# A change to a kernel

A Trainium2 kernel in Tile for eight cores. Each change is traced through the code before it is run; then its result is given, and at the end why.

## The inputs

From the reference program:

~~~python
kernel_name = 'mk_perceiver_d1_seqx_r4_843d24'
~~~

The reference program's inputs, by name, type and shape, before any split over the cores:

~~~text
x: bfloat16 [32, 64, 256]
ctx_768: bfloat16 [32, 1601, 192]
L0_xattn_Wq: bfloat16 [256, 1024]
L0_xattn_Wkv: bfloat16 [192, 2048]
L0_xattn_Wproj: bfloat16 [1024, 256]
L0_xattn_bproj: bfloat16 [256]
L0_attn_W_in: bfloat16 [1024, 256]
L0_attn_conv_w: bfloat16 [512, 4]
L0_attn_conv_b: bfloat16 [512]
L0_attn_W_xproj: bfloat16 [33, 512]
L0_attn_A_log: bfloat16 [16]
L0_attn_D_param: bfloat16 [512]
L0_attn_W_out: bfloat16 [256, 512]
L0_ffn_gW1: bfloat16 [256, 256]
L0_ffn_gb1: bfloat16 [256]
L0_ffn_gW2: bfloat16 [8, 256]
L0_ffn_gb2: bfloat16 [8]
L0_ffn_eW1: bfloat16 [8, 1024, 256]
L0_ffn_eb1: bfloat16 [8, 1024]
L0_ffn_eW2: bfloat16 [8, 256, 1024]
L0_ffn_eb2: bfloat16 [8, 256]
~~~

## The kernel

This version passes the check below.

~~~python
import concourse.bass as bass
from concourse import mybir
F32 = mybir.dt.float32
BF = mybir.dt.bfloat16
ACT = mybir.ActivationFunctionType
OP = mybir.AluOpType
AX = mybir.AxisListType
ENG = mybir.EngineType
CORES = [list(range(8))]
SHARD = ("core_a", "core_b", "hbm")
def input_shard_spec():
    return {
        "x": (SHARD, None, None),
        "ctx_768": (SHARD, None, None),
        "L0_ffn_eW1": (SHARD, None, None),
        "L0_ffn_eW2": (SHARD, None, None),
    }
def kernel(tc, ins, outs):
    nc = tc.nc
    out = outs[0]
    x_in, ctx_in = ins["x"], ins["ctx_768"]
    with (
        tc.sbuf_pool(name="const", bufs=1) as const,
        tc.sbuf_pool(name="data", bufs=1) as data,
        tc.sbuf_pool(name="work", bufs=2) as work,
        tc.sbuf_pool(name="ptp", bufs=4) as ptp,
        tc.sbuf_pool(name="w1", bufs=1) as w1,
        tc.psum_pool(name="ps", bufs=2) as ps_s,
        tc.psum_pool(name="po", bufs=1) as ps_o,
        tc.psum_pool(name="pm", bufs=2) as ps_m,
        tc.manual_schedule(engines={ENG.PE}),
    ):
        nc.scalar.preload_act_table_set("natural_log_exp_and_others")
        def sbig():
            return ps_s.tile([128, 2, 512], F32, name="s")
        def sm(shape, dt=F32):
            return ps_m.tile(shape, dt, name="m")
        wkv = ins["L0_xattn_Wkv"]
        xt = data.tile([128, 2, 256], BF, name="xt")
        nc.sync.dma_start(out=xt[:], in_=x_in.rearrange("(pr b) i c -> (b i) pr c", pr=2))
        wkv_lo = const.tile([128, 2048], BF, name="wkv_lo")
        wkv_hi = const.tile([64, 2048], BF, name="wkv_hi")
        nc.scalar.dma_start(out=wkv_lo[:, 0:1024], in_=wkv[0:128, 0:1024])
        nc.sync.dma_start(out=wkv_hi[:, 0:1024], in_=wkv[128:192, 0:1024])
        wq = w1.tile([128, 2, 1024], BF, name="wq", tag="u2")
        nc.scalar.dma_start(out=wq[:], in_=ins["L0_xattn_Wq"].rearrange("(k p) n -> p k n", p=128))
        ident = const.tile([128, 128], BF, name="ident")
        nc.gpsimd.memset(ident[:], 0.0)
        nc.gpsimd.affine_select(
            out=ident[:], in_=ident[:], compare_op=OP.not_equal, fill=1.0, base=0,
            pattern=[[-1, 128]], channel_multiplier=1,
        )
        neghalf = const.tile([128, 1], F32, name="neghalf")
        nc.gpsimd.memset(neghalf[:], -0.5)
        ctx = []
        for b in range(4):
            t = data.tile([128, 13, 194], BF, name=f"ctx{b}")
            nc.gpsimd.memset(t[:, :, 192:194], 1.0)
            src = ctx_in[b, 0:1536, :].rearrange("(p t) c -> p t c", t=12)
            step = 4 if b == 0 else 12
            for t0 in range(0, 12, step):
                nc.sync.dma_start(out=t[:, t0:t0 + step, 0:192], in_=src[:, t0:t0 + step, :])
            nc.sync.dma_start(out=t[0:65, 12, 0:192], in_=ctx_in[b, 1536:1601, :])
            ctx.append(t)
            if b == 0:
                nc.sync.dma_start(out=wkv_lo[:, 1024:2048], in_=wkv[0:128, 1024:2048])
                nc.sync.dma_start(out=wkv_hi[:, 1024:2048], in_=wkv[128:192, 1024:2048])
        def load(shape, nm, src, eng=nc.sync, dt=BF, pool=const, **kw):
            t = pool.tile(shape, dt, name=nm, **kw)
            eng.dma_start(out=t[:], in_=src)
            return t
        wproj = load([128, 8, 256], "wproj", ins["L0_xattn_Wproj"].rearrange("(k p) n -> p k n", p=128))
        bproj = load([1, 256], "bproj", ins["L0_xattn_bproj"].rearrange("(o n) -> o n", o=1))
        convw = load([128, 4, 4], "convw", ins["L0_attn_conv_w"].rearrange("(m p) k -> p m k", p=128))
        convb = load([1, 512], "convb", ins["L0_attn_conv_b"].rearrange("(o n) -> o n", o=1))
        wxp = load([33, 512], "wxp", ins["L0_attn_W_xproj"][:, :])
        alog = load([16, 1], "alog", ins["L0_attn_A_log"].rearrange("(s o) -> s o", o=1))
        dpar = load([128, 4], "dpar", ins["L0_attn_D_param"].rearrange("(m p) -> p m", p=128))
        wout = load([128, 2, 512], "wout", ins["L0_attn_W_out"].rearrange("(t p) d -> p t d", p=128))
        gw1 = load([128, 2, 256], "gw1", ins["L0_ffn_gW1"].rearrange("(t p) i -> p t i", p=128))
        gb1 = load([128, 2], "gb1", ins["L0_ffn_gb1"].rearrange("(t p) -> p t", p=128))
        gw2 = load([8, 256], "gw2", ins["L0_ffn_gW2"][:, :])
        gb2 = load([128, 8], "gb2", ins["L0_ffn_gb2"].rearrange("(o e) -> o e", o=1).broadcast_to([128, 8]))
        eb1 = load([8, 1024], "eb1", ins["L0_ffn_eb1"][:, :])
        eb2 = load([8, 256], "eb2", ins["L0_ffn_eb2"][:, :])
        def layernorm(src, dst):
            st = work.tile([128, 6], F32, name="ln_st")
            mv = work.tile([128, 2], F32, name="ln_mv")
            rs = work.tile([128, 1], F32, name="ln_rs")
            nc.vector.bn_stats(st[:], src)
            nc.vector.bn_aggr(mv[:], st[:])
            nc.vector.tensor_scalar(rs[:], mv[:, 1:2], 1e-5, None, OP.add)
            nc.gpsimd.tensor_tensor(rs[:], rs[:], neghalf[:], OP.pow)
            nc.vector.tensor_scalar(dst, src, mv[:, 0:1], rs[:], OP.subtract, OP.mult)
        xnT = data.tile([128, 2, 256], BF, name="xnT")
        wkT = w1.tile([128, 8, 256], BF, name="wkT", tag="u1")
        qp = data.tile([128, 2, 2, 16, 2, 64], BF, name="qp")
        def ln1(pr):
            xn = work.tile([128, 256], BF, name="xn")
            layernorm(xt[:, pr, :], xn[:])
            tp = sm([128, 2, 128], BF)
            for k in range(2):
                nc.tensor.transpose(tp[:, k, :], xn[:, k * 128:(k + 1) * 128], ident[:])
            nc.vector.tensor_copy(xnT[:, :, pr * 128:(pr + 1) * 128], tp[:])
        def g_wkT(hf):
            tp = sm([128, 4, 192], BF)
            for j in range(4):
                m = hf * 4 + j
                nc.tensor.transpose(tp[:, j, 0:128], wkv_lo[:, m * 128:(m + 1) * 128], ident[:])
                nc.tensor.transpose(tp[:, j, 128:192], wkv_hi[:, m * 128:(m + 1) * 128], ident[0:64, 0:64])
            nc.vector.tensor_copy(wkT[:, hf * 4:hf * 4 + 4, 0:192], tp[:])
            nc.vector.tensor_copy(wkT[:, hf * 4:hf * 4 + 4, 192:256], wkT[:, hf * 4:hf * 4 + 4, 128:192])
            yield
        def g_qp(pr, hf):
            q_ps = sm([128, 4, 128])
            for j in range(4):
                m = hf * 4 + j
                for k in range(2):
                    nc.tensor.matmul(q_ps[:, j, :], wq[:, k, m * 128:(m + 1) * 128],
                                     xnT[:, k, pr * 128:(pr + 1) * 128], start=(k == 0), stop=(k == 1))
            qT = w1.tile([128, 4, 128], BF, name="qT")
            nc.scalar.mul(qT[:], q_ps[:], 0.125)
            yield
            for mm in range(2):
                ps = [sm([128, 2, 2, 128]) for _ in range(2)]
                for j in range(2):
                    for g in range(2):
                        for p in range(2):
                            m = hf * 4 + mm * 2 + j
                            nc.tensor.matmul(
                                ps[p][:, j, g, :], wkT[p * 64:(p + 1) * 64, m, g * 128:(g + 1) * 128],
                                qT[p * 64:(p + 1) * 64, mm * 2 + j, :], start=True, stop=True)
                for p in range(2):
                    h0 = hf * 8 + mm * 4 + p
                    dst = qp[:, :, pr, h0:h0 + 3:2, :, :].rearrange("c g h b i -> c h g (b i)")
                    if p == 0:
                        nc.vector.tensor_copy(dst, ps[p][:])
                    else:
                        nc.scalar.copy(dst, ps[p][:])
                yield
        cts = {}
        def g_ctxT(b):
            cl = work.tile([128, 13, 128], BF, name="cl")
            ch = work.tile([128, 7, 128], BF, name="ch")
            cts[b] = (cl, ch)
            for t0 in range(0, 12, 4):
                tp = sm([128, 6, 128], BF)
                for i in range(4):
                    nc.tensor.transpose(tp[:, i, :], ctx[b][:, t0 + i, 0:128], ident[:])
                for i in range(4):
                    u = i % 2
                    nc.tensor.transpose(tp[u * 64:(u + 1) * 64, 4 + i // 2, :], ctx[b][:, t0 + i, 128:192], ident[:])
                nc.vector.tensor_copy(cl[:, t0:t0 + 4, :], tp[:, 0:4, :])
                nc.vector.tensor_copy(ch[:, t0 // 2:t0 // 2 + 2, :], tp[:, 4:6, :])
                yield
            tp = sm([128, 2, 128], BF)
            nc.tensor.transpose(tp[:, 0, 0:65], ctx[b][0:65, 12, 0:128], ident[0:65, 0:65])
            for u in range(2):
                nc.tensor.transpose(tp[u * 64:(u + 1) * 64, 1, 0:65], ctx[b][0:65, 12, 128:192], ident[0:65, 0:65])
            nc.vector.tensor_copy(cl[:, 12, 0:65], tp[:, 0, 0:65])
            nc.vector.tensor_copy(ch[:, 6, 0:65], tp[:, 1, 0:65])
            yield
        recs = data.tile([128, 4, 8], F32, name="recs")
        resT = data.tile([128, 8, 2, 2, 64], BF, name="resT")
        def q_rhs(b, hf):
            lo = qp[:, 0, b // 2, hf * 8:(hf + 1) * 8, b % 2, :]
            hi = [qp[u * 64:(u + 1) * 64, 1, b // 2, hf * 8:(hf + 1) * 8, b % 2, :] for u in range(2)]
            return lo, hi
        def s_quad(b, hf, t0):
            cl, ch = cts[b]
            lo, hi = q_rhs(b, hf)
            ss = [sbig(), sbig()]
            for i in range(4):
                nc.tensor.matmul(ss[i // 2][:, i % 2, :], cl[:, t0 + i, :], lo, start=True, stop=False)
            for i in range(4):
                u = i % 2
                nc.tensor.matmul(ss[i // 2][:, u, :], ch[u * 64:(u + 1) * 64, (t0 + i) // 2, :], hi[u],
                                 start=False, stop=True)
            pts = []
            for k in range(2):
                pt = ptp.tile([128, 2, 512], BF, name="pt")
                nc.scalar.activation(pt[:], ss[k][:], ACT.Exp)
                pts.append(pt)
            return [(hf, t0 + i, pts[i // 2], i % 2, 128) for i in range(4)]
        def s_tail(b):
            cl, ch = cts[b]
            s = sbig()
            for hf in range(2):
                lo, _ = q_rhs(b, hf)
                nc.tensor.matmul(s[0:65, hf, :], cl[:, 12, 0:65], lo, start=True, stop=False)
            for hf in range(2):
                _, hi = q_rhs(b, hf)
                nc.tensor.matmul(s[0:65, hf, :], ch[hf * 64:(hf + 1) * 64, 6, 0:65], hi[hf], start=False, stop=True)
            pt = ptp.tile([128, 2, 512], BF, name="pt")
            nc.scalar.activation(pt[0:65, :, :], s[0:65, :, :], ACT.Exp)
            return [(hf, 12, pt, hf, 65) for hf in range(2)]
        otile = {}
        def pv(b, items, first, last):
            for hf, t, pt, u, kk in items:
                if t == first[hf]:
                    otile[(b, hf)] = ps_o.tile([128, 2, 2, 256], F32, name="o")
                o = otile[(b, hf)]
                for r in range(4):
                    nc.tensor.matmul(
                        o[:, r // 2, r % 2, 0:193], pt[0:kk, u, r * 128:(r + 1) * 128], ctx[b][0:kk, t, 0:193],
                        start=(t == first[hf] and r % 2 == 0), stop=(t == last[hf] and r % 2 == 1),
                        skip_group_check=True)
                if t == last[hf]:
                    normalise(b, hf)
                    bg.appendleft(g_post(b, hf))
        ons = {}
        def normalise(b, hf):
            o4 = otile[(b, hf)][:].rearrange("p a b c -> p (a b) c")
            rec = recs[:, b, hf * 4:(hf + 1) * 4]
            nc.vector.reciprocal(rec, o4[:, :, 192])
            on = w1.tile([128, 4, 192], BF, name="on")
            nc.vector.tensor_tensor(on[:], o4[:, :, 0:192], rec.unsqueeze(2).broadcast_to([128, 4, 192]), OP.mult)
            ons[(b, hf)] = on
        def g_post(b, hf):
            on = ons[(b, hf)]
            ot_ps = sm([128, 2, 512], BF)
            for r in range(4):
                nc.tensor.transpose(ot_ps[:, 0, r * 128:(r + 1) * 128], on[:, r, 0:128], ident[:])
            for r in range(4):
                nc.tensor.transpose(ot_ps[0:64, 1, r * 128:(r + 1) * 128], on[:, r, 128:192], ident[:])
            ot = w1.tile([128, 2, 512], BF, name="ot")
            nc.vector.tensor_copy(ot[:, 0, :], ot_ps[:, 0, :])
            nc.scalar.copy(ot[0:64, 1, :], ot_ps[0:64, 1, :])
            yield
            r_ps = sm([128, 4, 128])
            for r in range(4):
                c0 = 1024 + (hf * 4 + r) * 128
                nc.tensor.matmul(r_ps[:, r, :], wkv_lo[:, c0:c0 + 128], ot[:, 0, r * 128:(r + 1) * 128],
                                 start=True, stop=False)
                nc.tensor.matmul(r_ps[:, r, :], wkv_hi[:, c0:c0 + 128], ot[0:64, 1, r * 128:(r + 1) * 128],
                                 start=False, stop=True)
            for p in range(2):
                nc.vector.tensor_copy(
                    resT[p * 64:(p + 1) * 64, hf * 4:(hf + 1) * 4, b // 2, b % 2, :],
                    r_ps[p * 64:(p + 1) * 64, :, p * 64:(p + 1) * 64])
            yield
        w1all = data.tile([128, 8, 2, 1024], BF, name="w1all")
        w2all = data.tile([128, 8, 8, 256], BF, name="w2all")
        def g_ffnw():
            e1 = load([128, 8, 256], "e1", ins["L0_ffn_eW1"][0].rearrange("(t p) i -> p t i", p=128), pool=w1, tag="u0")
            e2 = load([128, 2, 1024], "e2", ins["L0_ffn_eW2"][0].rearrange("(t p) o -> p t o", p=128), pool=w1, tag="u4")
            w1T = w1.tile([128, 2, 1024], BF, name="w1T", tag="u3")
            w2T = w1.tile([128, 8, 256], BF, name="w2T", tag="u5")
            for ki in range(2):
                p = sm([128, 8, 128], BF)
                for t in range(8):
                    nc.tensor.transpose(p[:, t, :], e1[:, t, ki * 128:(ki + 1) * 128], ident[:])
                nc.vector.tensor_copy(w1T[:, ki, :], p[:].rearrange("p t o -> p (t o)"))
                yield
            for th in range(2):
                p = sm([128, 8, 128], BF)
                for ko in range(8):
                    nc.tensor.transpose(p[:, ko, :], e2[:, th, ko * 128:(ko + 1) * 128], ident[:])
                nc.vector.tensor_copy(w2T[:, :, th * 128:(th + 1) * 128], p[:])
                yield
            with tc.collective(replica_groups=CORES, shared_outs=[w1all[:], w2all[:]], sems=2) as cc:
                s1, s2 = cc.sems
                i1 = cc.remote_dma_broadcast_einops(
                    w1all[:].rearrange("p r k o -> p r (k o)"), w1T[:].rearrange("p k o -> p (k o)"),
                    remote_sem=s1, repeat="R p f -> S p R f")
                i2 = cc.remote_dma_broadcast_einops(
                    w2all[:].rearrange("p r k o -> p r (k o)"), w2T[:].rearrange("p k o -> p (k o)"),
                    remote_sem=s2, repeat="R p f -> S p R f")
                cc.wait_inc(s1, i1, acquire=[w1all[:]])
                cc.wait_inc(s2, i2, acquire=[w2all[:]])
        mw = {}
        def g_mambaw():
            win = load([128, 8, 256], "win", ins["L0_attn_W_in"].rearrange("(t p) c -> p t c", p=128), pool=w1, tag="u4")
            diag = w1.tile([128, 4, 4, 128], BF, name="diag", tag="u0")
            convw32 = const.tile([128, 4, 4], F32, name="convw32")
            nc.vector.tensor_copy(convw32[:], convw[:])
            for m in range(4):
                for k in range(4):
                    nc.gpsimd.tensor_scalar(diag[:, m, k, :], ident[:], convw32[:, m, k:k + 1], None, OP.mult)
            wz = const.tile([128, 2, 4, 128], BF, name="wz")
            for kc in range(2):
                p = sm([128, 4, 128], BF)
                for m in range(4):
                    nc.tensor.transpose(p[:, m, :], win[:, 4 + m, kc * 128:(kc + 1) * 128], ident[:])
                nc.vector.tensor_copy(wz[:, kc, :, :], p[:])
            yield
            wxT = const.tile([128, 4, 48], BF, name="wxT")
            p = sm([128, 4, 34], BF)
            for m in range(4):
                nc.tensor.transpose(p[:, m, 0:33], wxp[:, m * 128:(m + 1) * 128], ident[0:33, 0:33])
            nc.vector.tensor_copy(wxT[:, :, 0:32], p[:, :, 0:32])
            nc.vector.tensor_copy(wxT[:, :, 32:48], p[:, :, 32:33].broadcast_to([128, 4, 16]))
            gw2T = const.tile([128, 2, 8], BF, name="gw2T")
            p = sm([128, 2, 8], BF)
            for k in range(2):
                nc.tensor.transpose(p[:, k, :], gw2[:, k * 128:(k + 1) * 128], ident[0:8, 0:8])
            nc.vector.tensor_copy(gw2T[:], p[:])
            yield
            woT = const.tile([128, 4, 256], BF, name="woT")
            woTD = const.tile([128, 4, 256], BF, name="woTD")
            p = sm([128, 4, 256], BF)
            for m in range(4):
                for t in range(2):
                    nc.tensor.transpose(p[:, m, t * 128:(t + 1) * 128], wout[:, t, m * 128:(m + 1) * 128], ident[:])
            nc.vector.tensor_copy(woT[:], p[:])
            nc.vector.tensor_tensor(woTD[:], woT[:], dpar[:].unsqueeze(2).broadcast_to([128, 4, 256]), OP.mult)
            aneg = const.tile([16, 1], F32, name="aneg")
            nc.scalar.activation(aneg[:], alog[:], ACT.Exp)
            nc.vector.tensor_scalar(aneg[:], aneg[:], -1.0, 0.0, OP.mult, OP.min)
            yield
            gw1T = const.tile([128, 2, 256], BF, name="gw1T")
            p = sm([128, 2, 256], BF)
            for t in range(2):
                for k in range(2):
                    nc.tensor.transpose(p[:, k, t * 128:(t + 1) * 128], gw1[:, t, k * 128:(k + 1) * 128], ident[:])
            nc.vector.tensor_copy(gw1T[:], p[:])
            gb1f = const.tile([128, 2], F32, name="gb1f")
            nc.vector.tensor_copy(gb1f[:], gb1[:])
            yield
            wc = w1.tile([128, 2, 4, 4, 128], BF, name="wc", tag="u6")
            for m in range(4):
                for kc in range(2):
                    p = sm([128, 512])
                    nc.tensor.matmul(p[:], win[:, m, kc * 128:(kc + 1) * 128], diag[:, m, :, :], start=True, stop=True)
                    if kc == 0:
                        nc.vector.tensor_copy(wc[:, kc, m, :, :], p[:].rearrange("c (k d) -> c k d", k=4))
                    else:
                        nc.scalar.copy(wc[:, kc, m, :, :], p[:].rearrange("c (k d) -> c k d", k=4))
                yield
            mw.update(wz=wz, wxT=wxT, woT=woT, woTD=woTD, aneg=aneg, gw1T=gw1T, gw2T=gw2T, gb1f=gb1f, wc=wc)
        ones_bf = const.tile([128, 128], BF, name="ones_bf")
        nc.gpsimd.memset(ones_bf[:], 1.0)
        tri = const.tile([128, 64], BF, name="tri")
        eye2 = const.tile([128, 64], F32, name="eye2")
        nc.gpsimd.memset(tri[:], 1.0)
        nc.gpsimd.memset(eye2[:], 1.0)
        for hb in range(2):
            sl = slice(hb * 64, (hb + 1) * 64)
            nc.gpsimd.affine_select(
                out=tri[sl, :], in_=tri[sl, :],
                compare_op=OP.is_ge, fill=0.0, base=0, pattern=[[1, 64]], channel_multiplier=-1)
            nc.gpsimd.affine_select(
                out=eye2[sl, :], in_=eye2[sl, :],
                compare_op=OP.is_equal, fill=0.0, base=0, pattern=[[1, 64]], channel_multiplier=-1)
        resetm = const.tile([16, 4, 32], F32, name="resetm")
        nc.gpsimd.memset(resetm[:], 1.0)
        nc.gpsimd.memset(resetm[:, :, 0:1], 0.0)
        zero16 = const.tile([16, 32], BF, name="zero16")
        nc.gpsimd.memset(zero16[:], 0.0)
        gts = []
        for i in range(2):
            t = const.tile([128, 128], BF, name=f"gt{i}")
            nc.gpsimd.memset(t[:], 0.0)
            gts.append(t)
        xpads = []
        for pr in range(2):
            t = data.tile([128, 2, 2, 67], BF, name=f"xpad{pr}")
            nc.gpsimd.memset(t[:, :, :, 0:3], 0.0)
            xpads.append(t)
        mean8 = const.tile([8, 128], F32, name="mean8")
        nc.gpsimd.memset(mean8[:], 1.0 / 32.0)
        identf = const.tile([128, 128], F32, name="identf")
        nc.gpsimd.tensor_copy(identf[:], ident[:])
        x2 = data.tile([128, 2, 256], F32, name="x2")
        x3T = data.tile([128, 2, 2, 128], BF, name="x3T")
        def silu(ps, dst, en):
            nc.scalar.activation(en, ps[:], ACT.Exp, scale=-1.0)
            nc.vector.tensor_scalar(en, en, 1.0, None, OP.add)
            nc.vector.reciprocal(en, en)
            nc.vector.tensor_tensor(dst, ps[:], en, OP.mult)
        def g_tail(pr):
            pj = sm([128, 256])
            nc.tensor.matmul(pj[:], ones_bf[0:1, :], bproj[:], start=True, stop=False)
            for m in range(8):
                nc.tensor.matmul(pj[:], resT[:, m, pr, :, :], wproj[:, m, :], start=False, stop=(m == 7))
            m1 = w1.tile([128, 2, 512], F32, name="m1", tag="u1")
            m2 = w1.tile([128, 4, 512], BF, name="m2", tag="u2")
            x1 = m2[:, 0, :].bitcast(F32)
            nc.vector.tensor_tensor(x1, pj[:], xt[:, pr, :], OP.add)
            xn2 = work.tile([128, 256], BF, name="xn")
            layernorm(x1, xn2[:])
            yield
            yield
            tp = sm([128, 2, 128], BF)
            for k in range(2):
                nc.tensor.transpose(tp[:, k, :], xn2[:, k * 128:(k + 1) * 128], ident[:])
            xp = xpads[pr]
            nc.vector.tensor_copy(xp[:, :, :, 3:67], tp[:].rearrange("p k (b i) -> p k b i", b=2))
            yield
            wc = mw["wc"]
            cv = sm([128, 4, 128])
            for m in range(4):
                nc.tensor.matmul(cv[:, m, :], convb[:, m * 128:(m + 1) * 128], ones_bf[0:1, :], start=True, stop=False)
                for k in range(4):
                    for kc in range(2):
                        nc.tensor.matmul(cv[:, m, :], wc[:, kc, m, k, :], xp[:, kc, :, k:k + 64],
                                         start=False, stop=(k == 3 and kc == 1))
                if m == 1:
                    yield
            xc = m2[:, 1, :].rearrange("p (m t) -> p m t", m=4)
            en = m1[:, 0, :].rearrange("p (m t) -> p m t", m=4)
            silu(cv, xc, en)
            yield
            zp = sm([128, 4, 128])
            for m in range(4):
                for kc in range(2):
                    nc.tensor.matmul(zp[:, m, :], mw["wz"][:, kc, m, :], xp[:, kc, :, 3:67],
                                     start=(kc == 0), stop=(kc == 1))
            yield
            xd = sm([16, 3, 128])
            for g in (2, 0, 1):
                for m in range(4):
                    nc.tensor.matmul(xd[:, g, :], mw["wxT"][:, m, g * 16:(g + 1) * 16], xc[:, m, :],
                                     start=(m == 0), stop=(m == 3))
            dt = w1.tile([16, 128], F32, name="dt")
            nc.vector.tensor_scalar(dt[:], xd[:, 2, :], 30.0, None, OP.min)
            nc.scalar.activation(dt[:], dt[:], ACT.Exp)
            nc.scalar.activation(dt[:], dt[:], ACT.Ln, bias=1.0)
            nc.vector.tensor_scalar(dt[:], dt[:], 0.001, 0.1, OP.max, OP.min)
            a = w1.tile([16, 128], F32, name="a")
            nc.vector.tensor_scalar(a[:], dt[:], mw["aneg"][:], -20.0, OP.mult, OP.max)
            cs = w1.tile([16, 2, 2, 32], F32, name="cs")
            csf = cs[:].rearrange("s b c t -> s (b c t)")
            nc.vector.tensor_tensor_scan(csf, resetm[:].rearrange("s c t -> s (c t)"), a[:], 0.0, OP.mult, OP.add)
            bb = w1.tile([16, 128], F32, name="bb")
            nc.vector.tensor_tensor(bb[:], xd[:, 0, :], dt[:], OP.mult)
            nc.vector.tensor_scalar(bb[:], bb[:], -10.0, 10.0, OP.max, OP.min)
            em = w1.tile([16, 128], F32, name="em")
            ep = w1.tile([16, 2, 2, 32], F32, name="ep")
            epf = ep[:].rearrange("s b c t -> s (b c t)")
            nc.scalar.activation(em[:], csf, ACT.Exp, scale=-1.0)
            nc.scalar.activation(epf, csf, ACT.Exp)
            btf = w1.tile([16, 2, 2, 32], F32, name="btf")
            nc.vector.tensor_tensor(btf[:].rearrange("s b c t -> s (b c t)"), bb[:], em[:], OP.mult)
            cb = w1.tile([16, 128], BF, name="cb")
            nc.vector.tensor_tensor(cb[:], xd[:, 1, :], epf, OP.mult)
            bt = w1.tile([16, 2, 2, 32], BF, name="bt")
            nc.vector.tensor_copy(bt[:], btf[:])
            b2 = w1.tile([16, 2, 32], BF, name="b2")
            nc.vector.tensor_tensor(b2[:], btf[:, :, 0, :], ep[:, :, 0, 31:32].broadcast_to([16, 2, 32]), OP.mult)
            yield
            xk_ps = sm([128, 4, 128], BF)
            for m in range(4):
                nc.tensor.transpose(xk_ps[:, m, :], xc[:, m, :], ident[:])
            xk = m2[:, 2, :].rearrange("p (m t) -> p m t", m=4)
            nc.vector.tensor_copy(xk, xk_ps[:])
            sz = m1[:, 1, :].rearrange("p (m t) -> p m t", m=4)
            silu(zp, sz, en)
            yield
            yield
            g_ps = sm([128, 64])
            for b in range(2):
                r0 = b * 64
                nc.tensor.matmul(g_ps[r0:r0 + 32, 0:32], bt[:, b, 0, :], cb[:, r0:r0 + 32], start=True, stop=True)
                nc.tensor.matmul(g_ps[r0:r0 + 32, 32:64], b2[:, b, :], cb[:, r0 + 32:r0 + 64], start=True, stop=True)
                nc.tensor.matmul(g_ps[r0 + 32:r0 + 64, 0:32], bt[:, b, 1, :], zero16[:], start=True, stop=True)
                nc.tensor.matmul(g_ps[r0 + 32:r0 + 64, 32:64], bt[:, b, 1, :], cb[:, r0 + 32:r0 + 64], start=True, stop=True)
            gt = gts[pr]
            for b in range(2):
                r0 = b * 64
                nc.vector.tensor_tensor(gt[r0:r0 + 64, r0:r0 + 64], g_ps[r0:r0 + 64, :], tri[r0:r0 + 64, :], OP.mult)
            yield
            yp = sm([128, 4, 128])
            for m in range(4):
                nc.tensor.matmul(yp[:, m, :], xk[:, m, :], gt[:], start=True, stop=True)
            y2 = m2[:, 3, :].rearrange("p (m t) -> p m t", m=4)
            nc.vector.tensor_tensor(y2, yp[:], sz, OP.mult)
            mo = sm([128, 256])
            for m in range(4):
                nc.tensor.matmul(mo[:], xc[:, m, :], mw["woTD"][:, m, :], start=(m == 0), stop=False)
            yield
            for m in range(4):
                nc.tensor.matmul(mo[:], y2[:, m, :], mw["woT"][:, m, :], start=False, stop=(m == 3))
            nc.vector.tensor_tensor(x2[:, pr, :], mo[:], x1, OP.add)
            xn3 = work.tile([128, 256], BF, name="xn")
            layernorm(x2[:, pr, :], xn3[:])
            yield
            yield
            tp = sm([128, 2, 128], BF)
            for k in range(2):
                nc.tensor.transpose(tp[:, k, :], xn3[:, k * 128:(k + 1) * 128], ident[:])
            nc.vector.tensor_copy(x3T[:, :, pr, :], tp[:])
            yield
        from collections import deque
        bg = deque()
        def step():
            while bg:
                g = bg[0]
                try:
                    next(g)
                    return
                except StopIteration:
                    bg.remove(g)
        def drain(*gens):
            for g in gens:
                for _ in g:
                    pass
                if g in bg:
                    bg.remove(g)
        ln1(0)
        drain(g_wkT(0))
        ln1(1)
        drain(g_qp(0, 0))
        ctg = [g_ctxT(b) for b in range(4)]
        drain(ctg[0])
        gen = {"wk1": g_wkT(1), "q01": g_qp(0, 1), "q10": g_qp(1, 0), "q11": g_qp(1, 1),
               "ffn": g_ffnw(), "mw": g_mambaw()}
        need = {
            (0, 1): ["wk1", "q01"], (1, 0): [ctg[1]], (2, 0): ["q10", ctg[2]],
            (2, 1): ["q11"], (3, 0): [ctg[3]],
        }
        bg.extend([gen["wk1"], gen["q01"], ctg[1], gen["q10"], gen["q11"], gen["ffn"], gen["mw"], ctg[2], ctg[3]])
        pend = None
        for b in range(4):
            first, last = {0: 0, 1: 12}, {0: 12, 1: 11}
            units = [(0, 0), (0, 4), (0, 8), (None, 12), (1, 0), (1, 4), (1, 8)]
            for hf, t0 in units:
                if t0 == 0:
                    for g in need.get((b, hf), []):
                        drain(gen[g] if isinstance(g, str) else g)
                if hf is None:
                    items = s_tail(b)
                else:
                    items = s_quad(b, hf, t0)
                step()
                if pend is not None:
                    pv(*pend)
                    step()
                pend = (b, items, first, last)
            if b == 2:
                bg.append(g_tail(0))
        pv(*pend)
        while bg:
            step()
        drain(g_tail(1))
        hT = w1.tile([128, 2, 4, 64], BF, name="hT", tag="u2")
        for mo in range(2):
            hp = sm([128, 256])
            for k in range(2):
                nc.tensor.matmul(hp[:], mw["gw1T"][:, k, mo * 128:(mo + 1) * 128], x3T[:, k, :, :],
                                 start=(k == 0), stop=(k == 1))
            nc.vector.tensor_scalar(hT[:, mo, :, :], hp[:].rearrange("p (b i) -> p b i", b=4),
                                    mw["gb1f"][:, mo:mo + 1], 0.0, OP.add, OP.max)
        hs = w1.tile([128, 2, 64], F32, name="hs", tag="u0")
        nc.vector.tensor_reduce(hs[:], hT[:].rearrange("p m b i -> p m i b"), AX.X, OP.add)
        hsb = w1.tile([128, 2, 64], BF, name="hsb")
        nc.vector.tensor_copy(hsb[:], hs[:])
        gp = sm([1, 8, 64])
        for e in range(8):
            for mo in range(2):
                nc.tensor.matmul(gp[:, e, :], mw["gw2T"][:, mo, e:e + 1], hsb[:, mo, :], start=(mo == 0), stop=(mo == 1))
        gpart = w1.tile([1, 512], F32, name="gpart", tag="u5")
        nc.vector.tensor_copy(gpart[:], gp[:].rearrange("p e i -> p (e i)"))
        gall = w1.tile([8, 512], F32, name="gall", tag="u3")
        with tc.collective(replica_groups=CORES, shared_outs=[gall[:]], sems=1) as cc:
            (s1,) = cc.sems
            i1 = cc.remote_dma_broadcast_einops(gall[:], gpart[:], remote_sem=s1, repeat="R p f -> S (R p) f")
            cc.wait_inc(s1, i1, acquire=[gall[:]])
        gbc_ps = sm([128, 8, 64])
        nc.tensor.matmul(gbc_ps[:], mean8[:], gall[:], start=True, stop=True)
        gbf = w1.tile([128, 8, 64], F32, name="gbf", tag="u1")
        gbc = w1.tile([128, 8, 64], BF, name="gbc")
        gb2b = gb2[:].unsqueeze(2).broadcast_to([128, 8, 64])
        nc.vector.tensor_tensor(gbc[:], gbc_ps[:], gb2b, OP.add)
        xs = data.tile([128, 8, 2, 256], BF, name="xs", tag="qp")
        y1 = data.tile([128, 8, 256], BF, name="y1", tag="ctx0")
        for e in range(8):
            nc.vector.tensor_tensor(
                xs[:, e, :, :].rearrange("p k (b i) -> p (k b) i", b=4),
                x3T[:].rearrange("p k r (b i) -> p (k r b) i", b=2),
                gbc[:, e:e + 1, :].broadcast_to([128, 8, 64]), OP.mult)
        nc.vector.tensor_tensor(gbf[:], gbc_ps[:], gb2b, OP.add)
        nc.vector.tensor_tensor(gbf[:], gbf[:], eye2[:].unsqueeze(1).broadcast_to([128, 8, 64]), OP.mult)
        gtok = w1.tile([128, 8], F32, name="gtok")
        nc.vector.tensor_reduce(gtok[:], gbf[:], AX.X, OP.add)
        gT = w1.tile([8, 2, 128], BF, name="gT")
        for mg in range(2):
            sp = [sbig(), sbig()]
            for e in range(8):
                for ki in range(2):
                    for j in range(4):
                        mo = mg * 4 + j
                        nc.tensor.matmul(sp[j // 2][:, j % 2, 0:256], w1all[:, e, ki, mo * 128:(mo + 1) * 128],
                                         xs[:, e, ki, :], start=(e == 0 and ki == 0), stop=False)
            if mg == 0:
                gt_ps = sm([8, 128])
                nc.tensor.transpose(gt_ps[:], gtok[:], identf[:])
                nc.vector.tensor_copy(gT[:], gt_ps[:].unsqueeze(1).broadcast_to([8, 2, 128]))
            for j in range(4):
                mo = mg * 4 + j
                nc.tensor.matmul(sp[j // 2][:, j % 2, 0:256], eb1[:, mo * 128:(mo + 1) * 128],
                                 gT[:].rearrange("e b i -> e (b i)"), start=False, stop=True)
            for jj in range(2):
                nc.scalar.activation(y1[:, mg * 4 + jj * 2:mg * 4 + jj * 2 + 2, :], sp[jj][:, :, 0:256], ACT.Relu)
        fin = data.tile([128, 2, 256], BF, name="fin")
        for tt in range(2):
            bp = sm([128, 256])
            nc.tensor.matmul(bp[:], gT[:, 0, :], eb2[:], start=True, stop=True)
            acc = work.tile([128, 256], F32, name="acc")
            nc.vector.tensor_tensor(acc[:], x2[:, tt, :], bp[:], OP.add)
            for eq in range(2):
                s = sbig()
                for ep_ in range(2):
                    e = eq * 4 + ep_ * 2
                    for ko in range(8):
                        nc.tensor.matmul(s[:, ep_, :], y1[:, ko, tt * 128:(tt + 1) * 128], w2all[:, e:e + 2, ko, :],
                                         start=(ko == 0), stop=(ko == 7))
                for ee in range(4):
                    e = eq * 4 + ee
                    dst = fin[:, tt, :] if e == 7 else acc[:]
                    nc.vector.scalar_tensor_tensor(
                        dst, s[:, ee // 2, (ee % 2) * 256:(ee % 2) * 256 + 256], gtok[:, e:e + 1], acc[:], OP.mult, OP.add)
        fall = w1.tile([128, 8, 512], BF, name="fall", tag="u6")
        with tc.collective(replica_groups=CORES, shared_outs=[fall[:]], sems=1) as cc:
            (s1,) = cc.sems
            i1 = cc.remote_dma_broadcast_einops(fall[:], fin[:].rearrange("p t c -> p (t c)"), remote_sem=s1,
                                                repeat="R p f -> S p R f")
            cc.wait_inc(s1, i1, acquire=[fall[:]])
        for pr in range(2):
            nc.sync.dma_start(
                out=out.rearrange("(r pr b) i c -> (b i) r pr c", r=8, pr=2)[:, :, pr, :],
                in_=fall[:].rearrange("p r (pr c) -> p r pr c", pr=2)[:, :, pr, :])
~~~

## The check

Each version is built for the chip and then run in the instruction-level simulator with its race detector on. The run must end, and the outputs must be finite and agree with the reference within bounds. A version can fail by a data race, a semaphore race, a deadlock, NaN or inf, wrong values, a read of memory that it has not written, or a refusal by the build. The simulator fills memory that was never written with NaN and refuses most reads of bytes that still belong to an earlier tile. Tile gives a tile its slot at its first write; tiles of one tag take their slots in the order in which the code first writes them, while other ready work may be reordered; a deadlock over slots is found when the kernel is built.

## Change 1, to the kernel above

~~~diff
--- before.py
+++ after.py
@@ -23,7 +23,7 @@
         tc.sbuf_pool(name="const", bufs=1) as const,
         tc.sbuf_pool(name="data", bufs=1) as data,
         tc.sbuf_pool(name="work", bufs=2) as work,
-        tc.sbuf_pool(name="ptp", bufs=4) as ptp,
+        tc.sbuf_pool(name="ptp", bufs=5) as ptp,
         tc.sbuf_pool(name="w1", bufs=1) as w1,
         tc.psum_pool(name="ps", bufs=2) as ps_s,
         tc.psum_pool(name="po", bufs=1) as ps_o,
@@ -207,7 +207,7 @@
                         skip_group_check=True)
                 if t == last[hf]:
                     normalise(b, hf)
-                    bg.appendleft(g_post(b, hf))
+                    posts.append([nstep[0] + 1, g_post(b, hf)])
         ons = {}
         def normalise(b, hf):
             o4 = otile[(b, hf)][:].rearrange("p a b c -> p (a b) c")
@@ -231,9 +231,11 @@
             for r in range(4):
                 c0 = 1024 + (hf * 4 + r) * 128
                 nc.tensor.matmul(r_ps[:, r, :], wkv_lo[:, c0:c0 + 128], ot[:, 0, r * 128:(r + 1) * 128],
-                                 start=True, stop=False)
+                                 start=(r == 0), stop=False, skip_group_check=True)
+            for r in range(4):
+                c0 = 1024 + (hf * 4 + r) * 128
                 nc.tensor.matmul(r_ps[:, r, :], wkv_hi[:, c0:c0 + 128], ot[0:64, 1, r * 128:(r + 1) * 128],
-                                 start=False, stop=True)
+                                 start=False, stop=(r == 3), skip_group_check=True)
             for p in range(2):
                 nc.vector.tensor_copy(
                     resT[p * 64:(p + 1) * 64, hf * 4:(hf + 1) * 4, b // 2, b % 2, :],
@@ -416,6 +418,7 @@
             nc.vector.tensor_scalar(dt[:], xd[:, 2, :], 30.0, None, OP.min)
             nc.scalar.activation(dt[:], dt[:], ACT.Exp)
             nc.scalar.activation(dt[:], dt[:], ACT.Ln, bias=1.0)
+            yield
             nc.vector.tensor_scalar(dt[:], dt[:], 0.001, 0.1, OP.max, OP.min)
             a = w1.tile([16, 128], F32, name="a")
             nc.vector.tensor_scalar(a[:], dt[:], mw["aneg"][:], -20.0, OP.mult, OP.max)
@@ -430,6 +433,7 @@
             epf = ep[:].rearrange("s b c t -> s (b c t)")
             nc.scalar.activation(em[:], csf, ACT.Exp, scale=-1.0)
             nc.scalar.activation(epf, csf, ACT.Exp)
+            yield
             btf = w1.tile([16, 2, 2, 32], F32, name="btf")
             nc.vector.tensor_tensor(btf[:].rearrange("s b c t -> s (b c t)"), bb[:], em[:], OP.mult)
             cb = w1.tile([16, 128], BF, name="cb")
@@ -483,7 +487,16 @@
             yield
         from collections import deque
         bg = deque()
+        posts = deque()
+        nstep = [0]
         def step():
+            nstep[0] += 1
+            while posts and posts[0][0] < nstep[0]:
+                try:
+                    next(posts[0][1])
+                    return
+                except StopIteration:
+                    posts.popleft()
             while bg:
                 g = bg[0]
                 try:
@@ -510,6 +523,7 @@
             (2, 1): ["q11"], (3, 0): [ctg[3]],
         }
         bg.extend([gen["wk1"], gen["q01"], ctg[1], gen["q10"], gen["q11"], gen["ffn"], gen["mw"], ctg[2], ctg[3]])
+        held = []
         pend = None
         for b in range(4):
             first, last = {0: 0, 1: 12}, {0: 12, 1: 11}
@@ -526,11 +540,14 @@
                 if pend is not None:
                     pv(*pend)
                     step()
-                pend = (b, items, first, last)
-            if b == 2:
-                bg.append(g_tail(0))
+                    if b == 2 and hf == 0 and t0 == 4:
+                        bg.append(g_tail(0))
+                if hf is None:
+                    pend, held = (b, items[0:1], first, last), items[1:]
+                else:
+                    pend, held = (b, held + items, first, last), []
         pv(*pend)
-        while bg:
+        while bg or posts:
             step()
         drain(g_tail(1))
         hT = w1.tile([128, 2, 4, 64], BF, name="hT", tag="u2")
~~~

### Trace

1. The hunks in order.
 - `ptp` goes from 4 to 5 buffers of tag `pt`, each [128,2,512] BF, 2048 B per partition.
 - `pv` appends `[nstep[0] + 1, g_post(b, hf)]` to `posts` instead of `bg.appendleft`.
 - `g_post`: the `r_ps` matmuls become two loops, with start only at r=0 and stop only at the last r=3. `r_ps` is one PSUM bank of tag `m`.
 - `g_tail`: two new yields, after the `Ln` and after the `epf` exponential. `zp` and `xd` (tag `m`, 2 slots) are live there.
 - `step` gains a counter and serves due posts first.
 - The main loop holds back the hf=1 tail item, moves `bg.append(g_tail(0))` to b=2, unit (0,4), and changes the final loop condition.

2. Space. The growth is 2048 B, so the total is formed with 32 B rounding.
 - `const`: `wkv_lo`/`wkv_hi` 8192; `wproj` 4096; `wz`, `woT`, `woTD`, `wout`, `eb1` 2048 each; `convb`, `wxp`, `gw1`, `gw1T` 1024 each; the rest small. Sum 31904.
 - `data`: four ctx 20224, `qp` 16384, `w1all` and `w2all` 65536, `resT` 4096, `x2` 2048, `xt`, `xnT`, `x3T`, `fin` 4096, xpads 1088, `recs` 128. Sum 113600.
 - `work`: 2 × (3328+1792+512+1024+96) = 13504.
 - `ptp`: 5 × 2048 = 10240.
 - `w1`: u0 to u5 24576, u6 8192, `qT`, `on`, `ot` 4608, the scan tiles 4224, `hsb`, `gbc`, `gtok`, `gT` 1824. Sum 43424.
 - Total 212672 B. The Trainium skill's SBUF page gives 224 KiB active minus 16 KiB of descriptor scratch, so about 208 KiB. It fits with under 320 B over. Small hidden constants are not printed, so this is tight but inside on what is shown.

3. Tail items and the held list. For b=0, `s_tail` gives (0,12,pt,0,65) and (1,12,pt,1,65). The first becomes `pend` alone, the second `held`. Unit (1,0) calls `pv` on the hf=0 item: t=12=last[0], start is false as first[0]=0, then `normalise`. Next `pend = held + items`, so hf=1, t=12 comes first at unit (1,4), where first[1]=12 allocates `o` with start at r=0 and r=2, one per bank. The last item is t=11 from (1,8). All 13 blocks are summed once per half. The batch b is the same for `held` and for the items it joins, and `held` is empty at each batch end.

4. Do the `pt` slots suffice? At unit (1,4) the live ones are the tail's 1, (1,0)'s 2 and the new 2: five, equal to the buffers. `pv` then frees three. At unit (1,0) the (0,8) tiles have already been consumed. No exponential waits on a later matmul of its own chain.

5. Timing of posts. Say the step before the finishing `pv` makes the counter n. The entry is n+1 and is due when the counter exceeds it, at n+2. The step after `pv` is n+1 and skips it. The next unit's first step runs stage one (`ot`), its second step stage two (`resT`). `StopIteration` later pops it, and the loop goes on to the next source.

6. Could `on` be rewritten before its transposes? hf=0 is normalised at unit (1,0), its post runs in both steps of unit (1,4), and hf=1 is normalised in the next batch's (0,0). At the end, hf=1 of b=3 is normalised after the loop, long after the previous post. One `on` slot and one `ot` slot therefore rotate cleanly.

7. Does `g_tail(0)` now read `resT` too early? It needs b=0 and b=1, every head. The last, (1,1), is normalised at b=2 unit (0,0). Its post runs at unit (0,4): stage one on the first step, stage two on the second, and the append line follows that second step. So the `resT` writes are in the trace before the projection reads them. `mw` is filled by an entry ahead of the tail in `bg`, and `q11`, the last user of `wq` and `wkT`, is ahead as well, so tags u1 and u2 are handed over in order.

8. `r_ps` accumulation. It is 4×128 fp32 = 2 KiB, one bank. r=0 with start clears the bits of the whole bank on all four quadrants, since M=128. For r=1,2,3 the low matmuls find clear bits and overwrite disjoint columns, as the Trainium skill's PSUM page states for one `first_mm` per bank. The `wkv_hi` loop then adds to all four. No second start comes between, and the copies read after the last write. The sums are the same as before.

9. The new yields and tag `m`. In the first gap `zp` and `xd` hold both slots. A post that becomes due there puts `ot_ps` transposes ahead of the remaining readers in PE order. Does PE then wait for something that waits on PE? `xd` still needs `bb` and `cb`, both vector work fed by `dt`, `a`, the scan and `ep`; every input but `xd` itself is on the vector or scalar engine and their tiles have free slots. Only `ENG.PE` is on a manual schedule, so ready vector work may go ahead while `ot_ps` waits. `cb` finishes, `xd` releases its slot, `ot_ps` proceeds, and `r_ps` takes the slot `ot_ps` leaves. `zp` needs only `silu`, which likewise requires no later matmul. The cycle does not close.

10. In the second gap `xd` still awaits `cb`, whose inputs are complete, so the same argument holds. `g_tail(1)` is drained alone, with its scan tiles freed by the first tail's finished readers.

11. Termination. `while bg or posts` with only an undue post raises the counter once per call, so the post becomes due within two calls. All posts end before `g_tail(1)`, so its `resT` is complete.

12. Weighing. The riskiest new access is `ot_ps` waiting behind `xd`; it is closed by `xd`'s remaining readers, `bb` and `cb`, having no PE input but `xd` itself. The narrow point is the space margin of under 320 B. No fault follows from the printed lines, so the forecast is that the version passes.

Verdict before the run: it passes the check (chance of passing: 83 in 100).

### Result

The version passed the check.

## Why change 1 passed

A near version deadlocked:

~~~text
concourse.bass_interp.DeadlockException: Deadlock detected!
Tile on_1686 (needed by I-1687, InstTensorTensor from kernel.py::217) is waiting for a slot of tag 'on' (without tag= or offset=, a tile's tag is its name) of pool 'w1' (bufs=1); all of that tag's slots are held by on_1480.
Tile o_1713 (needed by I-1714, InstMatmult from kernel.py::204) is waiting for a slot of tag 'o' (without tag= or offset=, a tile's tag is its name) of pool 'po' (bufs=1); all of that tag's slots are held by o_1519.
If the tiles on a line above must be live at the same time, raise bufs= for their tag or give some of them another tag.
[cut]
~~~

From that version to this one:

~~~diff
--- before.py
+++ after.py
@@ -208,5 +208,5 @@
                 if t == last[hf]:
                     normalise(b, hf)
-                    bg.insert(1, g_post(b, hf)) if bg else bg.append(g_post(b, hf))
+                    posts.append([nstep[0] + 1, g_post(b, hf)])
         ons = {}
         def normalise(b, hf):
@@ -488,5 +488,14 @@
         from collections import deque
         bg = deque()
+        posts = deque()
+        nstep = [0]
         def step():
+            nstep[0] += 1
+            while posts and posts[0][0] < nstep[0]:
+                try:
+                    next(posts[0][1])
+                    return
+                except StopIteration:
+                    posts.popleft()
             while bg:
                 g = bg[0]
@@ -539,5 +548,5 @@
                     pend, held = (b, held + items, first, last), []
         pv(*pend)
-        while bg:
+        while bg or posts:
             step()
         drain(g_tail(1))
~~~

The fragile place is the single slot of `on` in pool `w1` (bufs=1). `normalise` writes a new `on` for every half, and the old one is released only when the transposes that `g_post` traces have run. Stepping each post before the next `normalise` keeps the slot rotating.

Here `posts.append([nstep[0] + 1, g_post(b, hf)])` and `while posts and posts[0][0] < nstep[0]:` guarantee that. The step right after `pv` skips the post; the next unit's two steps run its two stages, ahead of anything in `bg`. The halves end at units (1,0) and the next batch's (0,0), several units apart, so every `on` has its readers traced in time.

The near version used `bg.insert(1, g_post(b, hf))`, which puts the post behind whichever generator stands at `bg[0]`. Counting steps through the printed code, half (2,1) is normalised at b=3, unit (0,0), while `g_tail(0)` stands at the head after two of its 16 yields. The eight steps up to `normalise(3, 0)` at unit (1,0) and the two before the next half's first matmul at unit (1,4) all go to `g_tail(0)`. `gen["mw"]` heads the queue earlier, but it ends soon enough for the post behind it to run. A later `normalise` then asked for `on_1686` while `on_1480` still had untraced transposes. The message shows that pair, and `o_1713` waiting on `o_1519`, whose reader is the blocked multiply into `on_1686`. PE is manually scheduled, so the matmul waiting for `o_1713` stands ahead of the late transposes, and the cycle closes. The rule comes from the message and the code; the build stopped, so nothing reached a chip.

The trace in hindsight. The forecast was right. Steps 5 and 6 decided it: a post is due two steps after its `pv`, before the next `normalise`, so the one `on` slot rotates. Step 4 holds: at unit (1,4) `pend` covers the tail's one `pt` tile and (1,0)'s two, the new quad adds two, and `pv` then frees three. Step 2's total of 212672 B covers every printed SBUF tile, the small `const` tiles included in the 31904 B; its margin is under 320 B. The pass settles that the space and the tag `m` order as traced in this version hold in the build and simulator.

To carry over. When a background generator that frees a one-slot tile is moved in a hand-stepped queue under manual PE order, count steps to confirm its readers are traced before the next tile of that tag is written.
